# A change to a kernel

A Trainium2 kernel in raw Bass. Each change is traced through the code before it is run; then its result is given, and at the end why.

## The inputs

From the reference program:

~~~python
kernel_name = 'mk_lm_tower_d2_tok_ids512_r4_b8dcfc'
~~~

The reference program's inputs, by name, type and shape:

~~~text
x: int32 [2, 1024]
L0_tok_emb_2: float32 [25000, 128]
L0_tok_emb_3: float32 [25000, 128]
L0_tok_emb_4: float32 [25000, 128]
L0_tok_proj_w: float32 [128, 384]
L0_tok_proj_b: float32 [128]
L0_attn_W_Q: float32 [8, 128, 16]
L0_attn_W_K: float32 [8, 128, 16]
L0_attn_W_V: float32 [8, 128, 16]
L0_attn_W_G: float32 [128, 128]
L0_attn_W_O: float32 [128, 128]
L0_attn_gn_weight: float32 [128]
L0_attn_gn_bias: float32 [128]
L0_ffn_Wr: float32 [8, 128]
L0_ffn_br: float32 [8]
L0_ffn_W1: float32 [8, 128, 256]
L0_ffn_b1: float32 [8, 256]
L0_ffn_W2: float32 [8, 256, 128]
L0_ffn_b2: float32 [8, 128]
L1_attn_Wq: float32 [8, 128, 128]
L1_attn_bq: float32 [8, 128]
L1_attn_Wk: float32 [8, 128, 128]
L1_attn_bk: float32 [8, 128]
L1_attn_Wv: float32 [8, 128, 128]
L1_attn_bv: float32 [8, 128]
L1_attn_Wo: float32 [1024, 128]
L1_ffn_gamma_norm: float32 [128]
L1_ffn_Wq_w: float32 [128, 16384]
L1_ffn_Wq_b: float32 [16384]
L1_ffn_Wkv_w: float32 [128, 2048]
L1_ffn_Wkv_b: float32 [2048]
L1_ffn_aw1_w: float32 [1024, 100]
L1_ffn_aw1_b: float32 [100]
L1_ffn_aw2_w: float32 [100, 100]
L1_ffn_aw2_b: float32 [100]
L1_ffn_wz_g1: float32 [16384]
L1_ffn_wz_w1: float32 [16384, 256]
L1_ffn_wz_b1: float32 [256]
L1_ffn_wz_g2: float32 [256]
L1_ffn_wz_w2: float32 [256, 128]
L1_ffn_wz_b2: float32 [128]
~~~

## The kernel

This version passes the check below. Parts that the changes do not touch are left out, as marked.

~~~python
# ... lines 1 to 4 stand in the diff
F32 = mybir.dt.float32
F32R = mybir.dt.float32r
PARTS = ((0, 0), (0, 1), (1, 0))
BF16 = mybir.dt.bfloat16
I32 = mybir.dt.int32
U32 = mybir.dt.uint32
ALU = mybir.AluOpType
ACT = mybir.ActivationFunctionType
AX = mybir.AxisListType
P = 128
B, S, D = 2, 1024, 128
NT = B * S // P
TB = S // P
BANK = 512
# ... lines 19 to 22 left out
G, GH = 8, 16
L = 100
QH = 5
NQ = -(-G * GH // QH)
PART = L // (QH - 1)
ROWS = L + PART
FF2 = 2 * D
START = 1
# ... lines 31 to 43 left out
class Core:
# ... lines 45 to 50 left out
    def sem(self, name):
        if not self.sems:
            self.ctx.callback(self.clear)
        self.sems.append(self.nc.alloc_semaphore(f"{self.tag}_{name}"))
        if not name.rstrip("0123456789").endswith(DMA_SEMS):
            self.primed.append(self.sems[-1])
        return self.sems[-1]
    def start(self):
        engines = (self.nc.sync, self.nc.gpsimd, self.nc.vector, self.nc.tensor, self.nc.scalar)
        for n, sem in enumerate(self.primed):
# ... lines 61 to 65 left out
class Norm:
    def __init__(self, core, h, ident, xT, psT, l2=False, xr=None, room=None, lift=None):
# ... lines 68 to 78 left out
        self.root = core.sem("norm_root")
# ... lines 80 to 85 left out
    def vector(self, e, meanwhile=None):
        nc, c = self.nc, Chain(e, self.chain)
        tot, mean, var, root, inv, norm = (self.stat[:, i, :] for i in range(6))
        halves = [slice(i * NT // 2, (i + 1) * NT // 2) for i in range(2)]
        quarters = [slice(i * NT // 4, (i + 1) * NT // 4) for i in range(4)]
# ... lines 91 to 94 left out
        def sum_squares():
            for i, tiles in enumerate(halves):
                e.wait_ge(self.squares, START + i + 1)
                nc.vector.tensor_reduce(var[:, tiles], self.sq[:, tiles], AX.X, ALU.add).then_inc(self.var_ready, 1)
            e.wait_ge(self.root, START + 1)
# ... lines 100 to 109 left out
        c.then(nc.vector.reciprocal(inv, root))
        e.wait_ge(self.centred, START + 2)
        if self.l2:
            e.wait_ge(self.root, START + 2)
            c.then(nc.vector.tensor_tensor(mean, norm, inv, ALU.mult))
# ... lines 115 to 119 left out
        if self.xr is not None:
            for g in range(NT // 4):
                cols = slice(g * BANK, (g + 1) * BANK)
                e.wait_ge(self.high, START + g + 1)
                e.wait_ge(self.xT_ready, START + g + 1)
                if self.lift is not None:
                    nc.vector.scalar_tensor_tensor(self.xr[:, 1, cols], self.xT[:, cols], self.rise[:], self.xr[:, 0, cols].bitcast(F32),
                                                   ALU.add, ALU.subtract).then_inc(self.xr_ready, 1)
                else:
                    nc.vector.tensor_tensor(self.xr[:, 1, cols], self.xT[:, cols], self.xr[:, 0, cols].bitcast(F32),
                                            ALU.subtract).then_inc(self.xr_ready, 1)
    def scalar(self, e):
        nc = self.nc
        var, root, norm = self.stat[:, 2, :], self.stat[:, 3, :], self.stat[:, 5, :]
        for i in range(2):
            tiles = slice(i * NT // 2, (i + 1) * NT // 2)
# ... lines 136 to 138 left out
        nc.scalar.activation(root, var, ACT.Sqrt, bias=self.eps[:], scale=1.0 / D).then_inc(self.root, 1)
        if self.l2:
            nc.scalar.activation(norm, var, ACT.Sqrt).then_inc(self.root, 1)
# ... lines 142 to 151 left out
    def turn(self, e, g):
        e.wait_ge(self.scaled, START + g + 1)
        if g >= 2:
            e.wait_ge(self.xT_ready, START + g - 1)
        for k in range(4):
            mm = e.transpose(self.psT[:, g % 2, k * P:(k + 1) * P], self.xc[:, 4 * g + k, :], self.ident[:])
        mm.then_inc(self.turned, 1)
    def tensor(self, e):
        for g in range(NT // 4):
            self.turn(e, g)
def front(nc, io, keep):
    h, ident, xT = keep["h"], keep["ident"], keep["xT"]
    U = B * H
    K = U * TB
    LAG = 7
    with ExitStack() as ctx:
# ... lines 168 to 178 left out
        full = room[:, 4 * BANK:8 * BANK].rearrange("p (a s) -> p a s", a=4)
# ... lines 180 to 228 left out
        group = lambda g: slice(4 * g, 4 * g + 4)
# ... lines 230 to 235 left out
        def _(e):
# ... lines 237 to 241 left out
            for i, src in enumerate(("WQ", "WQ_rot", "WK", "WK_rot")):
# ... lines 243 to 252 left out
            for n in range(U):
# ... lines 254 to 258 left out
                for which in range(2):
                    for j, pair in enumerate(SCORE_PARTS):
# ... lines 261 to 266 left out
        def _(e):
# ... lines 268 to 280 left out
            def split_values(b, hh):
                src = vals[:, b * TB:(b + 1) * TB, hh * DH:(hh + 1) * DH]
                high, low = of_head(slice(0, TB), hh, 0), of_head(slice(0, TB), hh, 1)
# ... lines 284 to 289 left out
            for part in range(2):
                for which in range(2):
                    dst = full[:, 2 + which]
# ... lines 293 to 307 left out
        def _(e):
# ... lines 309 to 325 left out
            def project(g):
                cols = slice(g * BANK, (g + 1) * BANK)
# ... lines 328 to 337 left out
                for which in range(2):
                    e.matmul(psS[:, which, 0, :], wqk[:, 2 * which], xT[:, cols], start=True, stop=True)
                    e.matmul(psS[:, which, 1, :], wqk[:, 2 * which + 1], xT[:, cols], start=True, stop=True).then_inc(s["proj_ready"], 1)
# ... lines 341 to 371 left out
            def turn(k):
                e.wait_ge(s["decayed"], START + k + 1)
                for half in range(2):
                    e.wait_ge(s[f"low_ready{half}"], START + k)
                    for j in range(4):
                        mm = e.transpose(psT[:, half, j * P:(j + 1) * P], probs[:, k % 4, (4 * half + j) * P:(4 * half + j + 1) * P], ident[:])
                    mm.then_inc(s["turned"], 1)
# ... lines 379 to 434 left out
        def _(e):
# ... lines 436 to 448 left out
            def take_part(g, part):
                for which in range(2):
# ... lines 451 to 455 left out
                    e.copy(qk_parts[:, which, part, g * BANK:(g + 1) * BANK], full[:, g % 2 * 2 + which]).then_inc(s["part_made"], 1)
# ... lines 457 to 663 left out
def experts(nc, io, keep):
    h, ident, xT = keep["h"], keep["ident"], keep["xT"]
    with ExitStack() as ctx:
# ... lines 667 to 671 left out
        norm = Norm(m, h, ident, xT, ps_t, xr=xr)
# ... lines 673 to 702 left out
        def _(e):
            e.wait_ge(w1_in, 16)
            e.wait_ge(norm.scaled, START + 4)
# ... lines 706 to 711 left out
        def _(e):
            def logits(g):
                e.wait_ge(norm.xT_ready, START + g + 1)
# ... lines 715 to 740 left out
            def hidden(c, x):
# ... lines 742 to 744 left out
                if x == 0:
                    e.wait_ge(norm.xr_ready, START + c + 1)
# ... lines 747 to 844 left out
def attention(nc, io, keep):
    h, ident, xT = keep["h"], keep["ident"], keep["xT"]
    U = B * H
    K = U * TB
    LAG = 7
    SCALE = float(D) ** -0.5
    with ExitStack() as ctx:
# ... lines 852 to 858 left out
        norm = Norm(m, h, ident, xT, psT, xr=xr, lift=1.0,
# ... lines 860 to 917 left out
        def _(e):
# ... lines 919 to 931 left out
            def fold_bias():
                e.wait_ge(norm.xT_ready, START + NT // 4)
# ... lines 934 to 957 left out
            def turn(k):
                e.wait_ge(s["normed"], START + k + 1)
                for half in halves_of(k):
                    e.wait_ge(s[f"low_ready{half}"], START + k)
                    if half == 0 and makes_keys(k + 1):
                        n, c = makes_keys(k + 1)
                        e.wait_ge(s["keys_ready"], START + 2 * n + c + 1)
                    if half == 0 and makes_values(k + 1):
                        n, i = makes_values(k + 1)
                        e.wait_ge(s["v_full_ready"], START + 2 * n + i + 1)
                    for j in range(4):
                        mm = e.transpose(psT[:, half, j * P:(j + 1) * P], probs[:, k % 4, (4 * half + j) * P:(4 * half + j + 1) * P], ident[:])
                    mm.then_inc(s["turned"], 1)
# ... lines 971 to 994 left out
            e.wait_ge(norm.xr_ready, START + NT // 4)
# ... lines 996 to 1142 left out
def latent(nc, io, keep):
    h, ident, xT = keep["h"], keep["ident"], keep["xT"]
    HL = QH * L
    NS = 2 * G * GH
    CH = 4
    with ExitStack() as ctx:
        m = Core(nc, ctx, "lat")
        ps_h = m.ps("ps_h", [P, 2, 2, BANK])
# ... lines 1151 to 1155 left out
        norm = Norm(m, h, ident, xT, ps_s, l2=True)
# ... lines 1157 to 1178 left out
        share = m.sb("share", [P, 2, 2, QH * FF2], F32R)
# ... lines 1180 to 1182 left out
        full = lambda q: heads_of(q) == QH
# ... lines 1184 to 1186 left out
        with ExitStack() as early:
# ... lines 1188 to 1227 left out
            tiles = lambda ch: slice(4 * ch, 4 * ch + 4)
# ... lines 1229 to 1231 left out
            fours = lambda i: slice(4 * i, 4 * i + 4)
# ... lines 1233 to 1249 left out
            def _(e):
# ... lines 1251 to 1255 left out
                for ch in range(CH):
                    e.wait_ge(norm.xT_ready, START + ch + 1)
# ... lines 1258 to 1270 left out
                for nth, i in enumerate(GRAMS):
# ... lines 1272 to 1274 left out
                for nth, i in enumerate(GRAMS):
# ... lines 1276 to 1278 left out
            def _(e):
# ... lines 1280 to 1285 left out
                norm.tensor(e)
                def hidden(ch):
                    e.wait_ge(norm.xT_ready, START + ch + 1)
# ... lines 1289 to 1296 left out
                def turn(ch):
                    e.wait_ge(wT_ready, START + ch + 1)
                    for i in range(4):
                        t = 4 * ch + i
                        mm = e.transpose(spare[ch][:, i * L:(i + 1) * L], wT[:, t * P:(t + 1) * P], ident[0:L, 0:L])
                    mm.then_inc(w_turned, 1)
# ... lines 1303 to 1309 left out
                turn(0)
                scores(2)
                turn(1)
                scores(3)
                turn(2)
                turn(3)
# ... lines 1316 to 1338 left out
                for g in range(G):
                    if g >= 4:
                        e.wait_ge(kv_ready, START + 2 * (g - 3))
                    for i, u in enumerate((uk, uv)):
# ... lines 1343 to 1345 left out
                def gram(i):
                    for j in range(4):
                        mm = e.matmul(gram_bank(i)[:, j * L:(j + 1) * L], vcT[:, 4 * i + j], vcT[:, 4 * i + j], start=(j == 0), stop=False,
                                      skip_group_check=True)
                    mm.then_inc(gram_made, 1)
                def move_diagonal(nth, i):
                    e.wait_ge(shift_ready, START + nth + 1)
                    for j in range(4):
                        dst, low = gram_bank(i)[:, j * L:(j + 1) * L], shifts[:, 4 * i + j]
                        e.matmul(dst, low, ones[0:L, 0:L], start=False, stop=False, skip_group_check=True)
                        mm = e.matmul(dst, ones[0:L, 0:L], low, start=False, stop=True, skip_group_check=True)
# ... lines 1357 to 1369 left out
                for i, (first, end) in enumerate(pieces(0)):
                    for j in range(first, end):
                        mm = e.matmul(bank(1 + i)[0:L, (j - first) * FF2:(j - first + 1) * FF2], vcg[:, 0, j, :], w1_in[:, 0, j, :],
                                      start=True, stop=True)
                    mm.then_inc(s["share_made"], 1)
                for nth, i in enumerate(GRAMS):
                    move_diagonal(nth, i)
            @block.scalar
            def _(e):
                norm.scalar(e)
# ... lines 1380 to 1396 left out
                for i, (first, end) in enumerate(pieces(0)):
                    e.wait_ge(s["share_made"], START + i + 1)
                    e.copy(share[0:L, 0, 0, first * FF2:end * FF2], bank(1 + i)[0:L, 0:(end - first) * FF2]).then_inc(s["share_high"], 1)
                for nth, i in enumerate(GRAMS):
# ... lines 1401 to 1403 left out
            def _(e):
                c = Chain(e, dve_chain)
                norm.vector(e)
# ... lines 1407 to 1464 left out
                for g in range(G):
                    e.wait_ge(kv_made, START + g + 1)
                    for i, (dst, ws, bias_cols) in enumerate(((kcT, wsk, bk), (vcT, wsv, bv_cols))):
# ... lines 1468 to 1474 left out
                for nth, i in enumerate(GRAMS):
# ... lines 1476 to 1482 left out
                for i, (first, end) in enumerate(pieces(0)):
                    cols = slice(first * FF2, end * FF2)
                    e.wait_ge(s["share_high"], START + i + 1)
                    e.tensor_tensor(share[0:L, 0, 1, cols], bank(1 + i)[0:L, 0:(end - first) * FF2], share[0:L, 0, 0, cols].bitcast(F32),
                                    ALU.subtract).then_inc(s["share_ready"], 1)
                for nth, i in enumerate(GRAMS):
# ... lines 1489 to 1494 left out
        with ExitStack() as late:
            m2 = Core(nc, late, "latm")
            K = B * NS
            LEAD = 8
# ... lines 1499 to 1503 left out
            attT = m2.sb("attT", [ROWS, 2, 2, BANK], F32R)
# ... lines 1505 to 1514 left out
            names = ("scores_ready topped shifted exped summed inv_ready weighted copied turned attT_high attT_ready z_ready z_weighed zz_added added "
# ... lines 1516 to 1522 left out
            FIVES = B * NQ
            group = lambda q, j: q // NQ * G + (q % NQ * QH + j) // GH
            runs = lambda q: [(j, max(i for i in range(heads_of(q)) if group(q, i) == group(q, j)) + 1) for j in range(heads_of(q))
                              if j == 0 or group(q, j) != group(q, j - 1)]
            blocks = [(q, c) for q in range(FIVES - 2) for c in range(2)] + [(q, c) for c in range(2) for q in (FIVES - 2, FIVES - 1)]
            steps = [(q, c, j) for q, c in blocks for j in range(heads_of(q))]
            first_step = lambda q, c: steps.index((q, c, 0))
            begins = [first_step(q, 0) for q in range(FIVES)] + [K]
            adds = lambda n: sum(1 for q, c, j in steps[:n] if j < QH - 1)
            KT = 4 * len(blocks)
            tile_of = lambda k: blocks[k // 4] + (k % 4,)
            heads_in = lambda k: heads_of(tile_of(k)[0])
            first_tile = lambda q, c: 4 * blocks.index((q, c))
            scored_at = []
# ... lines 1537 to 1560 stand in the diff
            units = [(b, c) for b in range(B) for c in range(2)]
            MIDDLE = {"norm": 0, "root": 3, "spread": 20, "wide": 30, "scale": 30, "tanh": 31, "gate": 33, "square": 34,
                      "power": 40, "power_root": 43, "result": 60, "pre": 60, "out_tanh": 60, "out": 63}
            ENDING = ({"norm": 506, "root": 506, "spread": 506, "wide": 507, "scale": 507, "tanh": 507, "gate": 508, "square": 508,
                       "power": 509, "power_root": 509, "result": 510, "pre": 511, "out_tanh": 511, "out": 511},
                      {"norm": 512, "root": 512, "spread": 512, "wide": 513, "scale": 513, "tanh": 513, "gate": 513, "square": 513,
                       "power": 514, "power_root": 514, "result": 514, "pre": 515, "out_tanh": 515, "out": 516})
            STEPS = 4
# ... lines 1569 to 1575 stand in the diff
            def rooting(n, stage):
                done = []
                for i, (b, c) in enumerate(units):
                    since = n - when(b, c, stage)
                    if b == 0 and since % QH == 0 and 0 <= since // QH < STEPS:
                        done.append((i, since // QH))
                    if b == 1:
# ... lines 1583 to 1589 stand in the diff
                return n in wk_at or n in share_at or any(b == 0 for stage in ("norm", "wide", "power", "result") for i, b, c in due(n, stage))
            taken = [m for m in range(-LEAD, scored_at[KT - 1] + 1) if uses_spare(m)]
            scores_of = [[scored_at[k] for k in range(u, KT, 2)] for u in range(2)]
            spare_of = {m: spare_index(m) for m in taken}
            returned = {}
            for m in taken:
                later = [x for x in scores_of[spare_of[m]] if x > m] + [x for x in taken if x > m and spare_of[x] == spare_of[m]]
                returned.setdefault(min(later + [scored_at[KT - 1] + 1]), []).append(m)
            def side(n, b, c):
                return spare_bank(n) if b == 0 else ps_s[:, c]
            def result_bank(n, b, c):
                return spare_bank(n) if b == 0 else (ps_s[:, 1], ps_z[:])[c]
            half_done = lambda b, c: max(n for n, (q, half, j) in enumerate(steps) if (q // NQ, half) == (b, c)) + 1
            def kept_in(n):
                return [c for b, c in units if n == half_done(b, c)]
            @block.sync
            def _(e):
                def load(q):
# ... lines 1608 to 1611 left out
                    e.dma_start(wq_in[:, u], io["wq_fives"][q % NQ]).then_inc(wq_loaded[u], 16)
                    e.dma_start(w1_in[:, u], io["w1_fives"][q % NQ]).then_inc(w1_loaded[u], 16)
                def move_rows(q):
                    u = q % 2
                    e.wait_ge(s["share_ready"], START + pieces_before(q) + 1)
                    for j in range(QH - 1):
                        e.dma_start(share[L:ROWS, u, :, j * FF2:(j + 1) * FF2].bitcast(F32),
                                    share[j * PART:(j + 1) * PART, u, :, (QH - 1) * FF2:QH * FF2].bitcast(F32)
# ... lines 1620 to 1624 left out
                for q in range(FIVES):
                    if full(q):
                        move_rows(q)
                    if q + 2 < FIVES:
# ... lines 1629 to 1636 left out
            def _(e):
# ... lines 1638 to 1642 left out
                def centre_wq(q):
                    e.wait_ge(s["wq_scaled"], START + q + 1)
                    e.wait_ge(s["wq_mean"], START + min(q, NQ - 1) + 1)
                    nc.gpsimd.tensor_tensor(wq[:], wq[:], wq_shift[:, q % NQ].unsqueeze(2).to_broadcast([P, QH, P]),
                                            ALU.add).then_inc(s["wq_ready"], 1)
                def scale_vc(q):
                    e.wait_ge(s["share_made"], START + pieces_before(max(0, q - 1)))
                    for j, end in runs(q):
                        g = group(q, j)
                        last = nc.gpsimd.tensor_tensor(vcg[:, q % 2, j:end], vcT[:, g:g + 1, :].to_broadcast([P, end - j, L]),
                                                       g1[:, q % NQ, j:end].unsqueeze(2).to_broadcast([P, end - j, L]), ALU.mult)
                    last.then_inc(s["vcg_ready"], 1)
                def weight(k):
                    u, n = k % 3, heads_in(k)
                    e.wait_ge(s["inv_ready"], START + k + 1)
                    if k >= SLOTS:
                        e.wait_ge(s["turned"], START + first_step(*tile_of(k - 4)[:2]))
# ... lines 1660 to 1662 left out
                def add_squares(n):
                    b, c = n // NS, steps[n][1]
                    dst = zz[0:L, b, c * BANK:(c + 1) * BANK]
                    e.wait_ge(s["z_weighed"], START + n + 1)
                    if n % NS in (0, QH):
# ... lines 1668 to 1670 left out
                        nc.gpsimd.tensor_tensor(dst, dst, zsq[0:L, n % 2], ALU.add).then_inc(s["zz_added"], 1)
                def spread_norm(i, c):
                    e.wait_ge(s["norm_inverted"], START + i + 1)
                    e.wait_ge(s["wide_ready"], START + i)
# ... lines 1675 to 1681 stand in the diff
                    if n in vc_at:
                        scale_vc(vc_at[n])
                    if n in wq_at:
                        scale_wq(wq_at[n])
                    if n - 3 in wq_at:
                        centre_wq(wq_at[n - 3])
# ... lines 1688 to 1690 left out
            def _(e):
                c = Chain(e, s["tail_chain"])
                def shift(k):
                    n = heads_in(k)
# ... lines 1695 to 1697 left out
                    if direct(k):
# ... lines 1699 to 1705 left out
                def total(k):
                    u, n = k % 3, heads_in(k)
                    e.wait_ge(s["exped"], START + k + 1)
                    if not summing(k):
# ... lines 1710 to 1712 left out
                def low(n):
                    w = width(n)
                    e.wait_ge(s["attT_high"], START + n + 1)
                    e.tensor_tensor(attT[0:w, n % 2, 1], ps_t[0:w, :], attT[0:w, n % 2, 0].bitcast(F32), ALU.subtract).then_inc(s["attT_ready"], 1)
                def weigh(n):
                    q, half, j = steps[n]
# ... lines 1719 to 1722 left out
                    e.scalar_tensor_tensor(zsq[0:L, n % 2], ps_z[0:L, :], linear[:, mine:mine + 1], attT[0:L, n % 2, 0].bitcast(F32),
# ... lines 1724 to 1730 left out
                def low_wk(q, bank):
                    e.wait_ge(s["wk_high"], START + q + 1)
                    cols = slice(0, heads_of(q) * L)
                    e.tensor_tensor(wk[:, q % 2, 1, cols], bank[:, cols], wk[:, q % 2, 0, cols].bitcast(F32), ALU.subtract).then_inc(s["wk_ready"], 1)
                def low_share(q, i, bank):
                    j, end = pieces(q)[i]
                    cols = slice(j * FF2, end * FF2)
                    e.wait_ge(s["share_high"], START + pieces_before(q) + i + 1)
                    e.tensor_tensor(share[0:L, q % 2, 1, cols], bank[0:L, 0:(end - j) * FF2], share[0:L, q % 2, 0, cols].bitcast(F32),
                                    ALU.subtract).then_inc(s["share_ready"], 1)
                def inverse_root(which, halves, step, floor, done):
                    x, y, tmp = sums[:, which, halves], inv[:, which, halves], newton[:, halves]
                    if step == 0:
                        c.then(e.tensor_scalar(x, x, floor, None, ALU.max))
                        c.then(e.tensor_scalar(y.bitcast(I32), x.bitcast(I32), 1, None, ALU.logical_shift_right))
                        c.then(e.tensor_scalar(y.bitcast(I32), y.bitcast(I32), -1.0, float(0x5f3759df), ALU.mult, ALU.add))
                    else:
# ... lines 1748 to 1759 left out
                def root_of_norm(i, b, half, step):
                    if b == 0 and half == 1:
                        return
                    halves = slice(0, 2) if b == 0 else slice(half, half + 1)
# ... lines 1764 to 1768 left out
                def root_of_power(i, half, step):
# ... lines 1770 to 1772 left out
                    inverse_root(1, slice(half, half + 1), step, 4e-24 / FF2, "power_inverted")
# ... lines 1774 to 1813 left out
                for n in range(-LEAD, END + 1):
# ... lines 1815 to 1818 left out
                    for i, b, half in due(n - 1, "norm"):
                        if b == 1:
                            keep_norm(i, half, side(n - 1, b, half))
                    for i, step in rooting(n - 1, "root"):
# ... lines 1823 to 1828 left out
                    for i, b, half in due(n - 1, "power"):
                        if b == 1:
                            keep_power(i, half, side(n - 1, b, half))
                    for i, step in rooting(n - 1, "power_root"):
                        root_of_power(i, units[i][1], step)
                    for i, b, half in due(n - 1, "out"):
# ... lines 1835 to 1846 stand in the diff
                    for i, b, half in due(n, "power"):
                        if b == 0:
                            keep_power(i, half, side(n, b, half))
                    for i, b, half in due(n, "scale"):
# ... lines 1851 to 1854 left out
                    if n - 2 in wq_at and wq_at[n - 2] < NQ:
                        mean_wq(wq_at[n - 2])
                    if n == -LEAD:
# ... lines 1858 to 1860 left out
            def _(e):
                def exponentials(k):
                    cols = slice(0, heads_in(k) * L)
                    if not direct(k):
                        e.wait_ge(s["shifted"], START + shifts_to(k))
                        e.activation(sc[:, k % 3, cols], sc[:, k % 3, cols], ACT.Exp).then_inc(s["exped"], 1)
# ... lines 1867 to 1871 left out
                    for j in range(heads_in(k)):
                        mine = slice(j * L, (j + 1) * L)
                        bend = e.activation(sc[:, k % 3, mine], ps_s[:, k % 2, mine], ACT.Exp, bias=top[:, k % 2, j:j + 1],
                                            accum_out=tot[:, k % 3, j:j + 1] if summing(k) else None)
                    bend.then_inc(s["exped"], 1)
                def copy_last(k):
                    if heads_in(k) < QH:
                        return
                    e.wait_ge(s["inv_ready"], START + k + 1)
                    if k >= SLOTS:
                        e.wait_ge(s["turned"], START + first_step(*tile_of(k - 4)[:2]))
# ... lines 1883 to 1885 left out
                def high(n):
# ... lines 1887 to 1890 left out
                    e.copy(attT[0:w, n % 2, 0], ps_t[0:w, :]).then_inc(s["attT_high"], 1)
                def high_wk(q, bank):
                    e.wait_ge(s["wk_made"], START + q + 1)
                    if q >= 2:
                        e.wait_ge(s["scores_ready"], START + first_tile(q - 2, 1) + 4)
                    cols = slice(0, heads_of(q) * L)
                    e.copy(wk[:, q % 2, 0, cols], bank[:, cols]).then_inc(s["wk_high"], 1)
                def high_share(q, i, bank):
                    j, end = pieces(q)[i]
                    e.wait_ge(s["share_made"], START + pieces_before(q) + i + 1)
                    if q >= 2:
                        e.wait_ge(s["added"], START + adds(begins[q - 1]))
                    e.copy(share[0:L, q % 2, 0, j * FF2:end * FF2], bank[0:L, 0:(end - j) * FF2]).then_inc(s["share_high"], 1)
                def keep_h(n, half):
                    e.wait_ge(s["added"], START + adds(n))
                    if n > NS + 4:
                        e.wait_ge(s["res_made"], START + half + 1)
                    for f in range(2):
                        e.copy(hT[:, half, f], ps_h[:, f, half, :]).then_inc(s["h_kept"], 1)
# ... lines 1910 to 1919 left out
                def square_h1(i, half):
                    if i == 3:
                        for f in range(2):
                            e.wait_ge(s["h1_ready"], START + i + f + 1)
                            e.activation(th[:, f], hT[:, half, f], ACT.Square, scale=FF2 ** -0.5).then_inc(s["h1_squared"], 1)
                        return
                    e.wait_ge(s["h1_ready"], START + i + 1)
                    e.activation(th[:], hT[:, half], ACT.Square, scale=FF2 ** -0.5).then_inc(s["h1_squared"], 1)
                def tanh_out(i):
# ... lines 1929 to 1943 stand in the diff
                    for i, b, half in due(n, "tanh"):
                        tanh(i, half)
                    for i, b, half in due(n, "square"):
                        square_h1(i, half)
# ... lines 1948 to 1950 left out
            def _(e):
                def free_scores(k):
                    if direct(k):
                        e.wait_ge(s["exped"], START + k + 1)
                    else:
                        e.wait_ge(s["shifted"], START + shifts_to(k))
                def free_spare(n):
                    if n in wk_at:
                        e.wait_ge(s["wk_ready"], START + wk_at[n] + 1)
                    if n in share_at:
                        q, i = share_at[n]
                        e.wait_ge(s["share_ready"], START + pieces_before(q) + i + 1)
                    if n < ENDING[0]["norm"]:
                        for i, b, c in due(n, "norm"):
# ... lines 1965 to 1971 left out
                def score(k):
                    q, c, i = tile_of(k)
                    tile, cols = q // NQ * TB + 4 * c + i, slice(0, heads_of(q) * L)
                    if i == 0:
                        e.wait_ge(s["wk_ready"], START + q + 1)
                    if k >= 2:
                        free_scores(k - 2)
                    for i, (x_part, w_part) in enumerate(PARTS):
                        mm = e.matmul(ps_s[:, k % 2, cols], xr[:, x_part, tile * P:(tile + 1) * P], wk[:, q % 2, w_part, cols],
# ... lines 1981 to 1987 left out
                def make_share(q, i, bank):
# ... lines 1989 to 1992 left out
                    for j in range(first, end):
                        mm = e.matmul(bank[0:L, (j - first) * FF2:(j - first + 1) * FF2], vcg[:, q % 2, j, :], w1_in[:, q % 2, j, :],
                                      start=True, stop=True)
                    mm.then_inc(s["share_made"], 1)
                def turn(n):
                    q, c, j = steps[n]
                    w, k = width(n), first_tile(q, c)
                    if j == 0:
                        e.wait_ge(s["weighted"], START + k + 4)
                        e.wait_ge(s["copied"], START + copied_by(k + 4))
                    e.wait_ge(s["attT_ready"], START + n)
# ... lines 2004 to 2030 stand in the diff
                    e.wait_ge(s["attT_ready"], START + n + 1)
                    for part in range(2):
                        mm = e.matmul(ps_z[0:L, :], forms[:, part, group(q, j)], attT[0:L, n % 2, part], start=(part == 0), stop=(part == 1))
                    mm.then_inc(s["z_ready"], 1)
# ... lines 2035 to 2037 left out
                def norm_z(i, b, c, bank):
                    final = (b, c) == (1, 1)
                    e.wait_ge(s["zz_added"], START + half_done(b, c) - int(final))
                    if final:
                        e.wait_ge(s["pre_ready"], START + i)
                    for t in range(4):
                        mm = e.matmul(bank[:, t:t + 1], zz[0:L, b, c * BANK + t * P:c * BANK + (t + 1) * P], mean_col[0:L], start=not final or t == 0, stop=not final,
                                      skip_group_check=True)
                    if final:
                        e.wait_ge(s["attT_ready"], START + K)
                        keep_awake(8)
                        e.wait_ge(s["z_weighed"], START + K)
                        for t in range(4):
                            mm = e.matmul(bank[:, t:t + 1], zsq[0:L, (K - 1) % 2, t * P:(t + 1) * P], mean_col[0:L], start=False, stop=True,
                                          skip_group_check=True)
# ... lines 2053 to 2058 left out
                def power(i, bank):
# ... lines 2060 to 2063 left out
                    for t, f in [(t, f) for f in range(2) for t in range(4)] if final else [(t, f) for t in range(4) for f in range(2)]:
                        if final and (t, f) == (0, 1):
                            e.wait_ge(s["h1_squared"], START + i + 2)
                        mm = e.matmul(bank[:, t:t + 1], th[:, f, t * P:(t + 1) * P], ones[:, 0:1], start=(f == 0 and (t == 0 or not final)), stop=(f == 1),
                                      skip_group_check=True)
# ... lines 2069 to 2076 left out
                def tail(n):
                    for i, b, c in due(n, "norm"):
                        norm_z(i, b, c, side(n, b, c)[:, 4 * c:] if b == 0 else side(n, b, c))
                    for i, b, c in due(n, "wide"):
                        widen(i, side(n, b, c))
                    for i, b, c in due(n, "power"):
                        power(i, side(n, b, c))
                    for i, b, c in due(n, "result"):
                        if (b, c) == (1, 1):
# ... lines 2086 to 2112 stand in the diff
                        tail(n)
PHASES = [front, experts, attention, latent]
def build(nc, io, phases=PHASES):
    with ExitStack() as ctx:
# ... lines 2117 to 2120 left out
def layout(inputs):
    f = {k: np.ascontiguousarray(v) for k, v in inputs.items()}
# ... lines 2123 to 2128 left out
    for n, (first, last) in enumerate(((1, 0), (1, 1), (2, 1))):
# ... lines 2130 to 2177 left out
    def fives(v):
        heads = np.zeros((NQ * QH,) + v.shape[1:], v.dtype)
        heads[:G * GH] = v
        return heads.reshape((NQ, QH) + v.shape[1:])
    a["g1"], a["bq"] = (fives(f[name].reshape(G * GH, D)).transpose(2, 0, 1) for name in ("L1_ffn_wz_g1", "L1_ffn_Wq_b"))
    a["wq_fives"] = fives(f["L1_ffn_Wq_w"].T.reshape(G * GH, D, D)).transpose(0, 2, 1, 3)
    a["w1_fives"] = fives(f["L1_ffn_wz_w1"].reshape(G * GH, D, FF2)).transpose(0, 2, 1, 3)
# ... lines 2185 to 2187 left out
    return {k: np.ascontiguousarray(v) for k, v in a.items()}
def kernel(**inputs):
    import concourse.bacc as bacc
    from concourse.bass_utils import run_bass_kernel_spmd
    nc = bacc.Bacc("TRN2", target_bir_lowering=False, num_devices=1)
    arrays = layout(inputs)
    io = {name: nc.dram_tensor(f"in_{name}", a.shape, mybir.dt.from_np(a.dtype), kind="ExternalInput").ap()
          for name, a in arrays.items()}
    io["out"] = nc.dram_tensor("out", (B, S, D), F32, kind="ExternalOutput").ap()
    build(nc, io)
    r = run_bass_kernel_spmd(nc, [{f"in_{name}": a for name, a in arrays.items()}], core_ids=[0])
    return r.results[0]["out"]
~~~

## The check

Each version is built for the chip and then run in the instruction-level simulator with its race detector on. The run must end, and the outputs must be finite and agree with the reference within bounds. A version can fail by a data race, a semaphore race, a deadlock, NaN or inf, wrong values, a read of memory that it has not written, or a refusal by the build. The simulator fills memory that was never written with NaN and refuses most reads of bytes that still belong to an earlier tile. The race detector takes semaphore waits and drains, with what follows from them, as order. Queue order serves between TensorE's matmuls and transposes, except in the row-tile case below; on another engine it does not order a compute instruction's write after an earlier compute instruction's read, whatever the distance. It also counts as data races, when nothing orders them, two engines on one PSUM bank and 32-partition quadrant, reads included; two matmuls from different row tiles of one tiling mode into one bank and quadrant; and two Pool instructions in which different Q7 cores both read or both write the same 16 partitions, the cores being counted from each operand's start partition. A wait on an engine's compute instruction covers its earlier compute instructions. Most reads of SBUF or PSUM bytes last written under another tensor's name are refused, padding included.

## Change 1, to the kernel above

~~~diff
--- before.py
+++ after.py
@@ -1,4 +1,5 @@
 from contextlib import ExitStack
+import itertools
 import numpy as np
 import concourse.bass as bass
 from concourse import mybir
@@ -1537,24 +1538,26 @@
             for k in range(KT):
                 q, c, i = tile_of(k)
                 behind = k >= 4 and heads_in(k - 4) < QH
-                scored_at.append(first_step(q, c) - ((6, 6, 5, 4) if behind else (8, 7, 6, 4))[i])
+                scored_at.append(first_step(q, c) - ((6, 6, 5, 4) if behind else (8, 7, 5, 4))[i])
             scored = lambda n: [k for k in range(KT) if scored_at[k] == n]
             last_scored = lambda n: max(k for k in range(KT) if scored_at[k] <= n)
-            direct = lambda k: True
-            summing = lambda k: k % 4 == 1
+            direct = lambda k: k % 4 != 1
+            summing = lambda k: k % 4 == 2
             shifts_to = lambda k: sum(1 for i in range(k + 1) if not direct(i))
             sums_to = lambda k: sum(1 for i in range(k + 1) if not summing(i))
-            idle = lambda n: 0 <= n < K and full(steps[n][0]) and steps[n][2] == QH - 1
-            exped_at = [n + 1 if (idle(n) or idle(n + 1)) and k + 2 < KT and scored_at[k + 2] > n + 1 else n for k, n in enumerate(scored_at)]
-            exping = lambda n: [k for k in range(KT) if exped_at[k] == n]
-            finished = lambda n: [k - 1 for k in exping(n) if k > 0] + [KT - 1] * (n == exped_at[KT - 1] + 1)
-            wk_at = {min(begins[q - 1] - (4 if q < 2 or full(q - 2) else 1), scored_at[first_tile(q, 0)] - 1): q for q in range(1, FIVES)}
+            later = lambda offsets: list(itertools.accumulate(
+                (n + (1 if k >= 4 and heads_in(k - k % 4 - 4) < QH else offsets[k % 4]) for k, n in enumerate(scored_at)), max))
+            totalled_at = later((1, 3, 1, 1))
+            copied_at = list(map(max, totalled_at, later((2, 3, 2, 2))))
+            totalled = lambda n: [k for k in range(KT) if totalled_at[k] == n]
+            copying = lambda n: [k for k in range(KT) if copied_at[k] == n]
+            wk_at = {min(begins[q - 1], scored_at[first_tile(q, 0)]) - 1: q for q in range(1, FIVES)}
             share_at = {}
             for q in range(1, FIVES):
                 for i in range(len(pieces(q))):
-                    share_at[begins[q - 1] + ((1, 3) if q == FIVES - 1 else (1, 2, 7) if full(q - 1) else (1, 2, 4))[i]] = (q, i)
-            wq_at = {max(n - (8 if q == FIVES - 1 else 6), 1 - LEAD): q for n, q in wk_at.items()}
-            vc_at = {begins[q - 1] - 1: q for q in range(1, FIVES)}
+                    share_at[begins[q - 1] + ((1, 3) if q == FIVES - 1 else (3, 4, 8) if full(q - 1) else (1, 2, 4))[i]] = (q, i)
+            wq_at = {(begins[q - 1] - (9 if q == FIVES - 1 else 7) if q > 1 else 1 - LEAD): q for q in range(1, FIVES)}
+            vc_at = {begins[q - 1] + (1 if full(q - 1) and q < FIVES - 1 else -1): q for q in range(1, FIVES)}
             width = lambda n: ROWS if full(steps[n][0]) and steps[n][2] < QH - 1 else L
             pieces_before = lambda q: sum(len(pieces(i)) for i in range(q))
             copied_by = lambda k: sum(1 for i in range(k) if heads_in(i) == QH)
@@ -1569,7 +1572,7 @@
             END = K + 8
             def when(b, c, stage):
                 if b == 0:
-                    return NS + 2 * QH + (0 if stage in ("norm", "root") else 14 * QH * c) + MIDDLE[stage]
+                    return NS + 2 * QH + 1 + (0 if stage in ("norm", "root") else 14 * QH * c) + MIDDLE[stage]
                 return ENDING[c][stage]
             def due(n, stage):
                 return [(i, b, c) for i, (b, c) in enumerate(units) if when(b, c, stage) == n]
@@ -1583,7 +1586,7 @@
                         done += [(i, step) for step in range(STEPS) if since == 0]
                 return done
             def spare_index(n):
-                return (last_scored(n) + 1) % 2
+                return (last_scored(n) + (1 if scored(n) else 0)) % 2
             def spare_bank(n):
                 return ps_s[:, spare_index(n)]
             def uses_spare(n):
@@ -1675,7 +1678,7 @@
                     nc.gpsimd.tensor_tensor(spread[:], ident[:].unsqueeze(1).to_broadcast([P, 4, P]),
                                             inv[:, 0, c].unsqueeze(2).to_broadcast([P, 4, P]), ALU.mult).then_inc(s["spread_ready"], 1)
                 for n in range(-LEAD, END):
-                    for k in finished(n):
+                    for k in totalled(n):
                         weight(k)
                     if 1 <= n < K:
                         add_squares(n - 1)
@@ -1835,12 +1838,12 @@
                         finish(i, b, half)
                     for k in scored(n):
                         shift(k)
-                    for k in finished(n):
+                    for k in totalled(n):
                         total(k)
-                    if n in wk_at:
-                        low_wk(wk_at[n], spare_bank(n))
-                    if n in share_at:
-                        low_share(*share_at[n], spare_bank(n))
+                    if n - 1 in wk_at:
+                        low_wk(wk_at[n - 1], spare_bank(n - 1))
+                    if n - 1 in share_at:
+                        low_share(*share_at[n - 1], spare_bank(n - 1))
                     for i, b, half in due(n, "norm"):
                         if b == 0:
                             keep_norm(i, half, side(n, b, half)[:, 4 * half:])
@@ -1929,15 +1932,15 @@
                     e.wait_ge(s["pre_ready"], START + i + 1)
                     e.activation(tx[:], pre[:], ACT.Tanh, scale=0.5).then_inc(s["tx_ready"], 1)
                 for n in range(-LEAD, END):
-                    if n in wk_at:
-                        high_wk(wk_at[n], spare_bank(n))
-                    if n in share_at:
-                        high_share(*share_at[n], spare_bank(n))
+                    if n - 1 in wk_at:
+                        high_wk(wk_at[n - 1], spare_bank(n - 1))
+                    if n - 1 in share_at:
+                        high_share(*share_at[n - 1], spare_bank(n - 1))
                     if 0 <= n + 1 < K:
                         high(n + 1)
-                    for k in exping(n):
+                    for k in scored(n):
                         exponentials(k)
-                    for k in finished(n):
+                    for k in copying(n):
                         copy_last(k)
                     for half in kept_in(n):
                         keep_h(n, half)
@@ -2004,27 +2007,25 @@
                     for i in range(4):
                         mm = e.transpose(ps_t[0:w, i * P:(i + 1) * P], att[:, (k + i) % SLOTS, j * ROWS:j * ROWS + w], ident[:])
                     mm.then_inc(s["turned"], 1)
-                def add(n):
+                def add(n, a_part):
                     (q, c, j), w = steps[n], width(n)
                     if full(q) and j == QH - 1:
                         return
-                    if j == 0:
+                    if a_part == 0 and j == 0:
                         e.wait_ge(s["share_ready"], START + pieces_before(q + 1))
                         if full(q):
                             e.wait_ge(rows_in[q % 2], 16 * (QH - 1) * sum(1 for i in range(q + 1) if full(i) and i % 2 == q % 2))
-                    if n % NS in (0, QH) and n >= NS:
+                    if a_part == 0 and n % NS in (0, QH) and n >= NS:
                         e.wait_ge(s["h_kept"], START + 2 * c + 2)
-                    e.wait_ge(s["attT_high"], START + n + 1)
-                    for a_part, w_parts in ((0, (0, 1)), (1, (0,))):
-                        if a_part == 1:
-                            e.wait_ge(s["attT_ready"], START + n + 1)
-                        for f in range(2):
-                            for w_part in w_parts:
-                                cols = slice(j * FF2 + f * P, j * FF2 + (f + 1) * P)
-                                mm = e.matmul(ps_h[:, f, c, :], share[0:w, q % 2, w_part, cols], attT[0:w, n % 2, a_part],
-                                              start=(n % NS in (0, QH) and (a_part, w_part) == (0, 0)),
-                                              stop=(n + 1 == half_done(q // NQ, c) and a_part == 1), skip_group_check=True)
-                    mm.then_inc(s["added"], 1)
+                    e.wait_ge(s["attT_high"] if a_part == 0 else s["attT_ready"], START + n + 1)
+                    for f in range(2):
+                        for w_part in ((0, 1), (0,))[a_part]:
+                            cols = slice(j * FF2 + f * P, j * FF2 + (f + 1) * P)
+                            mm = e.matmul(ps_h[:, f, c, :], share[0:w, q % 2, w_part, cols], attT[0:w, n % 2, a_part],
+                                          start=(n % NS in (0, QH) and (a_part, w_part) == (0, 0)),
+                                          stop=(n + 1 == half_done(q // NQ, c) and a_part == 1), skip_group_check=True)
+                    if a_part == 1:
+                        mm.then_inc(s["added"], 1)
                 def reduce_heads(n):
                     q, c, j = steps[n]
                     e.wait_ge(s["z_weighed"], START + n)
@@ -2086,27 +2087,26 @@
                             e.wait_ge(s["z_weighed"], START + K)
                         result(i, c, result_bank(n, b, c))
                 for n in range(-LEAD, END):
-                    behind = n - 1 in returned.get(n, ())
-                    if behind and 0 <= n < K:
-                        add(n)
+                    if 1 <= n <= K:
+                        reduce_heads(n - 1)
                     for made in returned.get(n, ()):
                         free_spare(made)
                     for k in scored(n):
                         score(k)
-                    if not behind and 0 <= n < K:
-                        add(n)
-                    if n in spare_of and last_scored(n) > 0:
-                        free_scores(last_scored(n) - 1)
+                    if 1 <= n <= K:
+                        add(n - 1, 1)
+                    if 0 <= n + 1 < K:
+                        turn(n + 1)
+                    if 0 <= n < K:
+                        add(n, 0)
+                    if n in spare_of:
+                        free_scores(last_scored(n) - (1 if scored(n) else 0))
                     if n in wk_at:
                         make_wk(wk_at[n], spare_bank(n))
                     if n in share_at:
                         make_share(*share_at[n], spare_bank(n))
                     if n <= scored_at[KT - 1]:
                         tail(n)
-                    if 0 <= n + 1 < K:
-                        turn(n + 1)
-                    if 0 <= n < K:
-                        reduce_heads(n)
                     if n > scored_at[KT - 1]:
                         free_scores(KT - 2)
                         free_scores(KT - 1)
~~~

### Trace

1. The diff, hunk by hunk.
 - `import itertools`: a name only.
 - Schedule tables: `scored_at` offset of tile 2 goes from 6 to 5. `direct` and `summing` change, and `totalled_at`/`copied_at` replace `exping`/`finished`. `wk_at`, `share_at`, `wq_at`, `vc_at` move.
 - `when`: the b == 0 stages move one step later.
 - `spare_index`: the PSUM bank `ps_s[:, 0 or 1]` lent to wk, share and tail work now depends on whether step n scores.
 - Pool loop: `weight(k)` runs at `totalled(n)`.
 - Vector loop: `total` at `totalled(n)`. `low_wk`/`low_share` run one step after the matmuls, still after `shift`.
 - Scalar loop: `high_wk`/`high_share` one step later, exponentials at `scored(n)`, `copy_last` at `copying(n)`.
 - `add` is split by `a_part` (bank `ps_h`, semaphores `attT_high`, `attT_ready`, `added`).
 - Tensor loop: new order `reduce_heads(n-1)`, `free_spare`, `score`, `add(n-1,1)`, `turn(n+1)`, `add(n,0)`, `free_scores`, `make_wk`, `make_share`, `tail`.

2. Constants. NS = 2·8·16 = 256, K = 512, NQ = 26, FIVES = 52. `heads_of` is left out, but 128 heads in fives leave 3 for q = 25 and q = 51. A full q takes 10 steps, a short one 6. Thus `begins[1]` = 10, `begins[24]` = 240, `begins[25]` = 250, `begins[26]` = 256, `begins[50]` = 496, `begins[51]` = 501.

3. `scored_at`, first trips. Block (0,0) with F = 0 scores at -8, -7, -5, -4. Block (0,1) with F = 5 scores at -3, -2, 0, 1. Block (1,0) scores at 2, 3, 5, 6. In these full blocks every fifth step (j = 4) scores nothing, and no step scores twice. The list is monotone here, so `last_scored` is well defined.

4. Does the lent bank collide on an ordinary trip? `share_at` for a full q-1 is begins + 3, 4, 8. At +3 a score `last` exists, so the spare is the bank of `last + 1`, guarded by `free_scores(last - 1)`. Step +4 scores nothing, so the spare is the bank of `last`, guarded by `free_scores(last)`. The next score, at +5, takes the +3 bank after `free_spare` waits `share_ready`, which Vector raises in its iteration +4. The +4 bank is next scored at +6, and Vector evacuates it in iteration +5. Both banks are ordered by waits.

5. `wk_at` on an ordinary trip: for q = 1, min(0, 2) - 1 = -1. For q = 2, min(10, 12) - 1 = 9. Score of q = 2 tile 0 comes at 12, while `low_wk(2)` runs in Vector iteration 10. There are two clear iterations between them. `wq_at` for q = 2 is 3, with the centring at 6, before 9.

6. `vc_at`: for q = 1 it is step 1. Pool waits `share_made` at `START + pieces_before(0)`, already met, and the share is made at step 3. For q = 2 it is step 11, and the wait covers the pieces of q = 0, the last readers of that `vcg` half. Placement and wait agree.

7. `add` split. Part 0 of n opens the group with `start` only at `(0, 0)`; part 1 of n follows in step n+1, before `add(n+1, 0)`. Tensor matmuls complete in program order, and `added` is raised only on the last part-1 matmul. The `share_ready`, `rows_in` and `h_kept` waits stay on part 0, which comes first. The removed single block loses no wait.

8. `totalled_at` against the three `sc` slots. With F the block start, tiles 0..3 are scored at F-8, F-7, F-5, F-4 and totalled at F-7, F-4, F-4, F-3. Tile 3 reuses tile 0's slot, totalled three steps earlier. The next block's tile 0, at F-3, reuses tile 1's slot, totalled at F-4. `copied_at` for tiles 1 and 2 gives F-4 and F-3, before the next block's scores at F-3 and F-2 respectively. The waits in lines 1867 to 1871 are left out; the placement alone shows no cycle.

9. Middle trip: the short q = 25. Block (25,0), F = 250, scores at 242, 243, 245, 246. Block (25,1), F = 253, is behind a short block: 247, 247, 248, 249. Block (26,0), F = 256, is also behind one, so tile 0 is scored at 256 - 6 = 250, and tiles 1..3 at 250, 251, 252.

10. `wk_at` for q = 26 is min(`begins[25]` = 250, 250) - 1 = 249. Is wk 26 ready when the score at 250 needs it? On TensorE, iteration 249 ends with `make_wk(26, ...)`. In iteration 250, `score` of that tile 0 runs `if i == 0: e.wait_ge(s["wk_ready"], START + q + 1)`, so it needs `wk_ready` to reach START + 27. That increment comes only from `low_wk(26)`.

11. Where does Vector issue it? The new line is `if n - 1 in wk_at: low_wk(wk_at[n - 1], ...)`, so in iteration 250. In that same iteration, ahead of it, stands `for k in scored(n): shift(k)`, with k = first_tile(26,0) and the tile after it. `shift(k)` consumes the score of tile k. Its opening lines 1695-1697, where the wait on `scores_ready` would sit, are left out; on TensorE that score has not been issued, and a `shift` without such a wait would read scores not yet made.

12. The cycle follows: TensorE holds the score at 250 for `wk_ready` 27; Vector holds `shift` at 250 for that score; `low_wk(26)` is behind `shift` in Vector's own queue, which the Trainium skill gives as strict FIFO. Scalar is no escape: `high_wk` at 250 comes first and only raises `wk_high`.

13. Could the bank loan hide this? It repeats it. At 249 a score exists, so the spare is the bank of the first score of 250; `returned[250]` holds 249 and `free_spare(249)` waits the same `wk_ready`. Under the old code `wk_at` was `begins[25] - 4` = 246 and `low_wk` ran in iteration 246, well before 250, so the passing version had no such cycle.

14. Remaining places. `share_at` for q = 26 starts at 251, whose spare is the bank scored at 252. `free_spare(251)` at 252 waits `share_ready`, while `low_share` sits in Vector iteration 252 after `shift` of that score: the same shape. For q = 51, tile 0 scores at 501 - 8 = 493 and `wk_at` is min(496, 493) - 1 = 492, again one step ahead only.

15. Weighing. Ordinary full blocks are consistent, and no operand there changes its legality. At step 250 the one-step delay of `low_wk` leaves TensorE and Vector waiting on each other, on every schedule. The forecast is a deadlock, the residual doubt being the left-out opening of `shift`.

Verdict before the run: it deadlocks (chance of passing: 6 in 100).

### Result

The version deadlocked.

~~~text
DeadlockException: Deadlock detected!
simulate(): machine quiescent with 7 timeline(s) still parked — deadlock:
  Core 0: DVE waits for PE, PE waits for DVE.
  Core 0: DVE is stuck at I-20842 (TensorReduce, kernel.py:1700): latm_scores_ready (Sem125) is 209 and must be >= 210. PE I-35535 (Matmult, kernel.py:1983) would add 1, but comes 3 instructions after I-35532, where PE is stuck; 207 more instructions would add to it.
  Core 0: PE is stuck at I-35532 (EventSemaphore, just before kernel.py:1983): lat_wk_ready (Sem112) is 27 and must be >= 28. DVE I-20854 (TensorTensor, kernel.py:1737) would add 1, but comes 6 instructions after I-20842, where DVE is stuck; 25 more instructions would add to it.
  Core 0: SP is stuck at I-14511 (DMACopy, kernel.py:1621): lat_share_ready (Sem120) is 78 and must be >= 79. DVE I-20880 (TensorTensor, kernel.py:1742) would add 1, but comes 20 instructions after I-20842, where DVE is stuck; 76 more instructions would add to it.
  Core 0: ACT is stuck at I-26988 (EventSemaphore, just before kernel.py:1894): latm_turned (Sem133) is 252 and must be >= 253. PE I-35544 (Matmult, kernel.py:2008) would add 1, but comes 10 instructions after I-35532, where PE is stuck; 260 more instructions would add to it.
  Core 0: PL is stuck at I-16318 (EventSemaphore, just before kernel.py:1663): latm_inv_ready (Sem130) is 208 and must be >= 209. DVE I-20852 (Reciprocal, kernel.py:1715) would add 1, but comes 5 instructions after I-20842, where DVE is stuck; 208 more instructions would add to it.
~~~

## Trying a fix

Steps 10 to 12 found it: DVE's `scores_ready` 210 is `shift(208)` at step 250, and PE's `wk_ready` 28 is `wk` for q = 26. Evacuations must precede `shift`. Loans at 251, 252, 492, 497 and 499 repeat the shape, so `wk_at` alone would not do.

~~~diff
--- before.py
+++ after.py
@@ -1837,12 +1837,12 @@
                     for i, b, half in due(n - 1, "out"):
                         finish(i, b, half)
+                    if n - 1 in wk_at:
+                        low_wk(wk_at[n - 1], spare_bank(n - 1))
+                    if n - 1 in share_at:
+                        low_share(*share_at[n - 1], spare_bank(n - 1))
                     for k in scored(n):
                         shift(k)
                     for k in totalled(n):
                         total(k)
-                    if n - 1 in wk_at:
-                        low_wk(wk_at[n - 1], spare_bank(n - 1))
-                    if n - 1 in share_at:
-                        low_share(*share_at[n - 1], spare_bank(n - 1))
                     for i, b, half in due(n, "norm"):
                         if b == 0:
~~~

At step n, `low_wk` and `low_share` need the copies that open the Scalar iteration and matmuls that TensorE issued at n - 1, so neither waits for a score of step n. Banks, slots and increment counts stay as they were. The new risk is a Scalar or Pool wait in left-out lines that reaches back to this iteration's `shift`, or a later fault hidden so far. The printed schedules show neither, so a pass is likely. Chance of passing: 86 in 100.

The patched version passed the check.

The pass confirms the cycle at step 250; the patched version was not run on a chip. The patch cures it with more order than needed. "Evacuations must precede `shift`" holds where a score of step n needs the bank lent at n - 1 or the `wk` made in it, not on ordinary trips: the bank lent at 9 is scored again at 11, yet the `shift` at 10 now stands behind `low_wk(2)`. That `shift`-first overlap is given up. No run tested the loans from 251 on alone.

## Why change 1 failed

The rule comes from the code's semaphore waits and the queues' order; the Trainium skill gives VectorE's queue as strict FIFO. In the passing kernel `wk_at` was 246 for q = 26 and `low_wk` ran in that same iteration, well before the score that needed it. The cycle needs no particular timing, so a chip would hang too (not run).

The trace in hindsight. Steps 10 to 12 decided it, with step 13 giving the second wait on the same semaphore.

Step 5 is false in "two clear iterations between them": between `low_wk(2)` in iteration 10 and the score at 12 lies only iteration 11.

Step 11 rested on the left-out opening of `shift`; the stuck TensorReduce settles that it waits on `scores_ready`.

Step 14's later cycles, the share at 251 and q = 51 at 492, recount correctly but were never reached before the patch. The first try adds the loans at 252, 497 and 499, whose banks are scored in the next step too. In the patched version `low_wk` and `low_share` stand ahead of `shift` in all of them, and the run got past them.

To carry over. When an evacuation is delayed by one or more loop steps on an in-order engine, find the trips where the consumer runs in the evacuation's new step or earlier, especially around short blocks. There, check whether the evacuation is queued behind an instruction that waits for that consumer.
